# A change to a kernel

A Trainium2 kernel in raw Bass for eight cores. Each change is traced through the code before it is run; then its result is given, and at the end why.

## The inputs

From the reference program:

~~~python
kernel_name = 'mk_macaron_d1_jaxref_1024_eda2f7'
def setup_inputs(seed: int = 0):
    np.random.seed(seed)
    _w = jnp.asarray
    def _L0_attn_setup():
        import jax, jax.numpy as jnp
        import numpy as np
        from jax import lax
        D_MODEL = 1024
        N_HEADS = 8
        D_HEAD = 64
        D_INNER = N_HEADS * D_HEAD
        B, T = (4, 4096)
        LN_EPS = 1e-05
        NORM_EPS = 1e-12
        key = jax.random.key(seed)
        ks = jax.random.split(key, 6)
        s_proj = (2.0 / (D_MODEL + D_INNER)) ** 0.5
        x = jax.random.normal(ks[0], (B, T, D_MODEL), jnp.float32)
        Wq = jax.random.normal(ks[1], (D_MODEL, D_INNER), jnp.float32) * s_proj
        Wk = jax.random.normal(ks[2], (D_MODEL, D_INNER), jnp.float32) * s_proj
        Wv = jax.random.normal(ks[3], (D_MODEL, D_INNER), jnp.float32) * s_proj
        Wa = jax.random.normal(ks[4], (D_MODEL, D_INNER), jnp.float32) * s_proj
        ba = jnp.full((D_INNER,), 3.0, jnp.float32)
        Wo = jax.random.normal(ks[5], (D_INNER, D_MODEL), jnp.float32) * s_proj
        gamma = jnp.ones((D_MODEL,), jnp.float32)
        beta = jnp.zeros((D_MODEL,), jnp.float32)
        return {'x': x, 'Wq': Wq, 'Wk': Wk, 'Wv': Wv, 'Wa': Wa, 'ba': ba, 'Wo': Wo, 'gamma': gamma, 'beta': beta}
    _L0_attn_in = _L0_attn_setup()
    def _L0_ffn_setup():
        import jax, jax.numpy as jnp
        import numpy as np
        BS, L, D = (4, 2048, 1024)
        H, E, K = (8, 16, 2)
        HD = D // H
        I = 4096 // H
        key = jax.random.key(seed)
        ks = jax.random.split(key, 10)
        s = lambda k, shp, fan: jax.random.normal(k, shp, jnp.float32) / np.sqrt(fan)
        return {'x': jax.random.normal(ks[0], (BS, L, D), jnp.float32), 'Wm': s(ks[1], (D, D), D), 'bm': jnp.zeros((D,), jnp.float32), 'expert_emb': jax.random.normal(ks[2], (HD, E), jnp.float32), 'W1': s(ks[3], (E, HD, I), HD), 'b1': jnp.zeros((E, I), jnp.float32), 'W2': s(ks[4], (E, I, HD), I), 'b2': jnp.zeros((E, HD), jnp.float32), 'Wo': s(ks[5], (D, D), D), 'bo': jnp.zeros((D,), jnp.float32)}
    _L0_ffn_in = _L0_ffn_setup()
    _d = {
        "L0_attn_x": _L0_attn_in["x"],
        "L0_attn_Wq": _L0_attn_in["Wq"],
        "L0_attn_Wk": _L0_attn_in["Wk"],
        "L0_attn_Wv": _L0_attn_in["Wv"],
        "L0_attn_Wa": _L0_attn_in["Wa"],
        "L0_attn_ba": _L0_attn_in["ba"],
        "L0_attn_Wo": _L0_attn_in["Wo"],
        "L0_attn_gamma": _L0_attn_in["gamma"],
        "L0_attn_beta": _L0_attn_in["beta"],
        "L0_ffn_Wm": _L0_ffn_in["Wm"],
        "L0_ffn_bm": _L0_ffn_in["bm"],
        "L0_ffn_expert_emb": _L0_ffn_in["expert_emb"],
        "L0_ffn_W1": _L0_ffn_in["W1"],
        "L0_ffn_b1": _L0_ffn_in["b1"],
        "L0_ffn_W2": _L0_ffn_in["W2"],
        "L0_ffn_b2": _L0_ffn_in["b2"],
        "L0_ffn_Wo": _L0_ffn_in["Wo"],
        "L0_ffn_bo": _L0_ffn_in["bo"],
    }
    _x0 = _d["L0_attn_x"]
    _d["L0_attn_x"] = jax.random.normal(jax.random.fold_in(jax.random.key(seed), 1), (8, 4096, 1024), dtype=_x0.dtype)
    del _x0
    return _d
~~~

## The kernel

This version passes the check below. Parts that the changes do not touch are left out, as marked.

~~~python
import numpy as np
import ml_dtypes
from contextlib import ExitStack
import concourse.bass as bass
import concourse.mybir as mybir
from concourse.bass_utils import run_bass_kernel_spmd
F32 = mybir.dt.float32
BF16 = mybir.dt.bfloat16
I32 = mybir.dt.int32
AF = mybir.ActivationFunctionType
ALU = mybir.AluOpType
AX = mybir.AxisListType
D = 1024
T = 4096
NE = 16
H = 8
DI = 512
NB = 32
BPC = 4
NCH = NB // BPC
BS = 256
SUB = BPC * 128 * H
NX = (2 * SUB) // BS + NE - 1
NGRP = (NX + 3) // 4
LN_EPS = 1e-5
NORM_EPS_SQ = 1e-24
class Waiter:
    def __init__(self, eng):
        self.eng = eng
        self.seen = {}
    def wait_ge(self, sem, value):
        if value > 0 and self.seen.get(id(sem), 0) < value:
            self.eng.wait_ge(sem, value)
            self.seen[id(sem)] = value
class Ring:
    def __init__(self, slots):
        self.slots = slots
        self.count = 0
        self.slot = {}
        self.last = [None] * slots
    def take(self, key):
        i = self.count % self.slots
        before, self.last[i] = self.last[i], key
        self.slot[key] = i
        self.count += 1
        return i, before
PACK = 6
NWORD = (NX + PACK - 1) // PACK
class ExpertAddress:
    def __init__(self, eng, name, words, i, shift, size):
        self.eng = eng
        self.reg = eng.alloc_register(name)
        down = 4 * (i % PACK) - shift
        eng.reg_alu(self.reg, words[i // PACK], abs(down),
                    ALU.logical_shift_right if down >= 0 else ALU.logical_shift_left)
        eng.reg_alu(self.reg, self.reg, (NE - 1) << shift, ALU.bitwise_and)
        self.value = bass.RuntimeValue.of_register_unchecked(self.reg).with_bounds(
            min_val=0, max_val=(NE - 1) << shift)
        self.names = {eng.lower_val(self.value * size).name}
    def at(self, table, width):
        return table[:, bass.ds(self.value, width)]
    def used(self, instr):
        for a in instr.ins.ins:
            if isinstance(a, mybir.RegisterAccessPattern):
                self.names.add(a.regref)
        return instr
    def free(self):
        for n in sorted(self.names):
            self.eng.free_register(bass.RegisterHandle(n, self.eng.engine))
        self.eng.free_register(self.reg)
SEMS = """c_in w_wm w_w1 w_w2 w_wo w_t zx
xl0 xl1 xl2 xl3 xc0 xc1 xs0 xs1
xg0 xg1 xg2 xg3 yg0 yg1 yg2 sc0 sc1
ga0 ga1 ga2 ga3
p_wt p_we p_lb p_at p_h p_l p_rt p_rr p_et p_w1 p_y p_ct p_wo
a_xnT a_ex a_g a_cT
v_ini v_wt v_we v_st v_ln v_xn v_h v_r v_mb v_rt v_pos v_et v_xT v_y v_cm v_cb v_xo v_d v_dl w_rst w_rs2
tl0 tl1 tl2 tl3 tc0 tc1 ts0 ts1
q_tx q_z q_k q_n q_q q_v q_kt q_at q_o q_u q_wo
b_xT b_e b_sp b_sq b_kev b_nl b_eq b_ek b_sc b_v b_kT b_oT
u_ini u_ve u_rr u_ln b_r a_ln v_ve u_xn u_p u_pm u_n2 u_pk u_qt u_kt u_at u_sd u_uu u_su u_s2 u_x2
g_xr""".split()
def build_program():
    nc = bass.Bass("TRN2", target_bir_lowering=False)
    def din(name, shape, dt=F32):
        return nc.dram_tensor(name, shape, dt, kind="ExternalInput").ap()
    d_x = din("xin", [128, NB, D])
    d_wm = din("wm", [128, 8, D])
    d_wo = din("wo", [128, 8, D])
    d_w1 = din("w1", [4, 128, NE * 128])
    d_w2 = din("w2", [4, 128, NE * 128])
    d_emb = din("emb", [128, NE])
    d_b1 = din("b1", [128, 4, NE])
    d_b2 = din("b2", [1, NE * 128])
    d_bm = din("bm", [1, D])
    d_bmc = din("bmc", [128, H])
    d_bo = din("bo", [1, D])
    d_wq = din("wq", [128, 8, DI])
    d_wk = din("wk", [128, 8, DI])
    d_wv = din("wv", [128, 8, DI])
    d_wa = din("wa", [128, 8, DI])
    d_woa = din("woa", [128, 4, D])
    d_ba = din("ba", [128, 4])
    d_gamma = din("gamma", [128, 8])
    d_beta = din("beta", [128, 8])
    d_ident = din("ident", [128, 128], BF16)
    d_tri = din("tri", [128, 128], BF16)
    d_ones = din("ones", [128, 128], BF16)
    d_hmat = din("hmat", [128, 128], BF16)
    d_hilo = din("hilo", [2, 2])
    d_ce = din("ce", [128, NE])
    d_jv = din("jv", [128, 16])
    d_iob = din("iob", [1, 2, NWORD * PACK])
    d_rst = din("rst", [128, 512], BF16)
    d_rst128 = din("rst128", [128, 512], BF16)
    d_mask2 = din("mask2", [128, 2, 64], BF16)
    d_out = nc.dram_tensor("xo", [128, NB, D], F32, kind="ExternalOutput").ap()
    x1_d = nc.dram_tensor("x1_d", [128, NB, D], BF16).ap()
    x2_d = nc.dram_tensor("x2_d", [128, NB, D], BF16).ap()
    xd = [nc.dram_tensor(f"xd{i}", [NX * BS, 128], BF16).ap() for i in range(2)]
    yd = [nc.dram_tensor(f"yd{i}", [NX * BS, 128], BF16).ap() for i in range(3)]
    with ExitStack() as root:
        E = root.enter_context
        def sb(name, shape, dt):
            return E(nc.sbuf_tensor(name, shape, dt))
# ... lines 126 to 147 left out
        with ExitStack() as fs:
            F = fs.enter_context
            def fsb(name, shape, dt):
                return F(nc.sbuf_tensor(name, shape, dt))
# ... lines 152 to 156 left out
            xnT = fsb("xnT", [128, 8, 512], BF16)
            hs = [fsb(f"hs{i}", [128, BPC, D], BF16) for i in range(2)]
            xt = [fsb(f"xt{i}", [128, 4, 256], BF16) for i in range(4)]
            xT = [fsb(f"xT{i}", [128, 256], BF16) for i in range(3)]
# ... lines 161 to 181 left out
            ps_tp = F(nc.psum_tensor("ps_tp", [128, 2, 1024], BF16))
            ps_acc = F(nc.psum_tensor("ps_acc", [128, 2, 1024], F32))
            ps_y = F(nc.psum_tensor("ps_y", [128, 2, 512], F32))
# ... lines 185 to 191 left out
        with ExitStack() as asx:
            A = asx.enter_context
            def asb(name, shape, dt):
                return A(nc.sbuf_tensor(name, shape, dt))
# ... lines 196 to 213 left out
            vb = [asb(f"vb{i}", [128, 4, 512], BF16) for i in range(2)]
            kT = [asb(f"kT{i}", [128, 4, 128], BF16) for i in range(2)]
            at = [asb(f"at{i}", [128, 8, 128], BF16) for i in range(2)]
            oT = [asb(f"oT{i}", [128, 4, 128], BF16) for i in range(2)]
            st32 = asb("st32", [128, 4, 128], F32)
            stb = [asb(f"stb{i}", [128, 4, 128], BF16) for i in range(2)]
            su = asb("su", [128, 4, 64], F32)
            xr = [asb(f"xr{i}", [128, D], F32) for i in range(2)]
            x2s = [asb(f"x2s{i}", [128, D], BF16) for i in range(2)]
            tst = asb("tst", [128, 4, 2, 6], F32)
            tmv = asb("tmv", [128, 4, 2], F32)
            tr = asb("tr", [128, 6, 4], F32)
            rr = [asb(f"rr{i}", [128, 2, 4], F32) for i in range(3)]
            npm = [asb(f"npm{i}", [128, 4, 4], F32) for i in range(2)]
            dpe = [asb(f"dpe{i}", [128, 4, 4], F32) for i in range(2)]
            ee = [asb(f"ee{i}", [128, 3, 4, 4], F32) for i in range(2)]
            pj = A(nc.psum_tensor("pj", [128, 3, 512], F32))
            ps_t = A(nc.psum_tensor("ps_t", [128, 1024], BF16))
            ps_a = A(nc.psum_tensor("ps_a", [128, 2, 2, 4, 64], F32))
            ps_o = A(nc.psum_tensor("ps_o", [128, 4, 128], F32))
            ps_u = A(nc.psum_tensor("ps_u", [128, 4, 128], F32))
        s = {n: E(nc.semaphore(n + "_sem")) for n in SEMS}
        block = E(nc.Block())
        r_tp, r_acc, r_y, r_pj, r_t = Ring(2), Ring(2), Ring(2), Ring(3), Ring(1)
        def given_back(key):
            kind, n, i = key
            return {"WT": ("v_wt", n + 1), "WE": ("v_we", n + 1),
                    "AT": ("a_xnT", 4 * n + i + 1), "CT": ("a_cT", 4 * n + i + 1),
                    "ET": ("v_xT", NX * n + i + 1),
                    "H": ("v_h", 4 * n + i + 1), "W1": ("a_g", 4 * (NX * n + i) + 4),
                    "WO": ("v_xo", 4 * n + i + 1),
                    "L": ("v_st", n + 1), "RT": ("v_rt", n + 1), "RR": ("v_pos", n + 1),
                    "Y": ("v_y", NX * n + i + 1),
                    "TZ": ("b_e", 4 * n + i + 1), "TK": ("b_kev", 4 * n + i + 1),
                    "TN": ("u_n2", 4 * n + i + 1), "TQ": ("u_qt", 4 * n + i + 1),
                    "TV": ("b_v", 4 * n + i + 1), "TX": ("b_xT", 8 * n + 2 * i + 2),
                    "KT": ("b_kT", 4 * n + i + 1), "TO": ("u_x2", 8 * n + i + 1)}[kind]
        def steps(f):
            for t in range(-3, NCH + 2):
                yield [8 * f + c if 0 <= c < NCH else None for c in (t + 3, t + 2, t, t - 2)]
        LN_I = (2, 4, 6, 8)
        XN_I = (24, 25, 26, 27)
        AT_I = (0, 2, 4, 6)
        L_I, R_I, RT_I, RR_I = 8, 9, 16, 19
        CB_I = (23, 28, 33, 38)
        CT_I = (26, 31, 36, 41)
        CW_I = (28, 33, 38, 43)
        XO_I = (29, 34, 39, 44)
        XS_I = (30, 35, 40, 45)
        def ffn_done(W, f):
            W.wait_ge(s["v_xo"], 4 * NCH * (f + 1))
            W.wait_ge(s["xs0"], 16 * 2 * NCH * (f + 1))
            W.wait_ge(s["xs1"], 16 * 2 * NCH * (f + 1))
        def attention_done(W):
            W.wait_ge(s["u_x2"], 8 * NCH)
            W.wait_ge(s["ts0"], 16 * 2 * NCH)
            W.wait_ge(s["ts1"], 16 * 2 * NCH)
        @block.sync
        def _(e):
            W = Waiter(e)
            def load_experts(n, g):
                q = NGRP * n + g
                nb = min(4, NX - 4 * g)
                W.wait_ge(s["p_we"], 9)
                if q >= 4:
                    n0, g0 = divmod(q - 4, NGRP)
                    W.wait_ge(s["p_et"], NX * n0 + min(4 * g0 + 4, NX))
                W.wait_ge(s[f"sc{n % 2}"], 16 * 64 * (n // 2 + 1))
                e.dma_start(out=xt[q % 4][:, 0:nb, :],
                            in_=xd[n % 2][1024 * g:1024 * g + BS * nb, :].rearrange(
                                "(b p j) c -> p b (j c)", p=128, j=2)).then_inc(s[f"xg{q % 4}"], 16)
            def store_experts(n, g):
                q = NGRP * n + g
                nb = min(4, NX - 4 * g)
                W.wait_ge(s["v_y"], NX * n + min(4 * g + 4, NX))
                W.wait_ge(s["v_cb"], 4 * (n - 2))
                e.dma_start(out=yd[n % 3][1024 * g:1024 * g + BS * nb, :].rearrange(
                                "(b p j) c -> p b (j c)", p=128, j=2),
                            in_=ys[q % 3][:, 0:nb, :]).then_inc(s[f"yg{q % 3}"], 16)
            def ffn(f):
                half = [t[:].bitcast(BF16)[:, 0:D] for t in (xa if f else [])]
                xcv = [t[:].bitcast(BF16)[:, 0:D] if f else t[:] for t in xc]
                xov = [t[:] if f else t[:].bitcast(BF16)[:, 0:D] for t in xo]
                src = x2_d if f else d_x
                dst = d_out if f else x1_d
                e.dma_start(out=rst[:], in_=d_rst).then_inc(s["w_rst"], 16)
                e.dma_start(out=bmB[:], in_=d_bm.broadcast_to([128, D])).then_inc(s["w_rst"], 16)
                def load_blocks(n):
                    W.wait_ge(s["v_xn"], 4 * n)
                    for b in range(BPC):
                        e.dma_start(out=half[b] if f else xa[b][:],
                                    in_=src[:, 4 * (n % NCH) + b, :]).then_inc(s[f"xl{b}"], 16)
                load_blocks(NCH * f)
                for ln, a, ex, cb in steps(f):
                    if ex is not None:
                        load_experts(ex, 0)
                        load_experts(ex, 1)
                    for i in range(NX):
                        if ex is not None and i % 4 == 0:
                            if i // 4 + 2 < NGRP:
                                load_experts(ex, i // 4 + 2)
                            if i >= 4:
                                store_experts(ex, i // 4 - 1)
                        if ln is not None and i == 30 and (ln + 1) % NCH:
                            load_blocks(ln + 1)
                        if cb is not None and i in XS_I:
                            b = XS_I.index(i)
                            u = 4 * cb + b
                            W.wait_ge(s["v_xo"], u + 1)
                            e.dma_start(out=dst[:, 4 * (cb % NCH) + b, :],
                                        in_=xov[u % 2]).then_inc(s[f"xs{u % 2}"], 16)
                        if cb is not None:
                            for b in ((0, 1) if i == 12 else (2,) if i == XS_I[0] else (3,) if i == XS_I[1] else ()):
                                u = 4 * cb + b
                                W.wait_ge(s["v_xo"], u - 1)
                                W.wait_ge(s["v_ini"], 16)
                                e.dma_start(out=xcv[u % 2],
                                            in_=src[:, 4 * (cb % NCH) + b, :]).then_inc(s[f"xc{u % 2}"], 16)
                    if ex is not None:
                        store_experts(ex, NGRP - 1)
                W.wait_ge(s["xs0"], 16 * 2 * NCH * (f + 1))
                W.wait_ge(s["xs1"], 16 * 2 * NCH * (f + 1))
            def attention():
                ffn_done(W, 0)
                e.dma_start(out=rst128[:], in_=d_rst128).then_inc(s["w_rs2"], 16)
                for c in range(-3, NCH + 1):
                    for b in range(4):
                        if c + 3 < NCH and b == 2:
                            W.wait_ge(s["u_xn"], 4 * (c + 3))
                            for j in range(4):
                                e.dma_start(out=tx[j][:], in_=x1_d[:, 4 * (c + 3) + j, :]).then_inc(s[f"tl{j}"], 16)
                        if 0 <= c < NCH:
                            u = 4 * c + b
                            W.wait_ge(s["g_xr"], u - 1)
                            e.dma_start(out=txc[u % 2][:], in_=x1_d[:, u, :]).then_inc(s[f"tc{u % 2}"], 16)
                        u = 4 * c + b - 1
                        if 0 <= u < NB:
                            W.wait_ge(s["u_x2"], 2 * u + 2)
                            e.dma_start(out=x2_d[:, u, :], in_=x2s[u % 2][:]).then_inc(s[f"ts{u % 2}"], 16)
                W.wait_ge(s["ts0"], 16 * 2 * NCH)
                W.wait_ge(s["ts1"], 16 * 2 * NCH)
            for dst, src in [
                    (ident[:], d_ident), (tri[:], d_tri), (ones[:], d_ones), (hmat[:], d_hmat),
                    *((b1c[m][:], d_b1[:, m, :]) for m in range(4)), (hilo[:], d_hilo),
                    (ce[:], d_ce), (jv[:], d_jv), (iob[:], d_iob), (gam[:], d_gamma), (bet[:], d_beta),
                    (ba_raw[:], d_ba), (mask2[:], d_mask2),
                    (xo[0][0:2, :], d_b2[0:1, 0:D].broadcast_to([2, D])),
                    (xo[1][0:2, :], d_b2[0:1, D:2 * D].broadcast_to([2, D])),
                    (xc[0][0:2, :], d_bo.broadcast_to([2, D])), (xc[1][:, 0:H], d_bmc)]:
                e.dma_start(out=dst, in_=src).then_inc(s["c_in"], 16)
            ffn(0)
            attention()
            ffn(1)
        @block.gpsimd
        def _(e):
            W = Waiter(e)
            def scatter(n):
                W.wait_ge(s["zx"], 16 * 12)
                W.wait_ge(s["v_d"], n + 1)
                W.wait_ge(s["v_h"], 4 * n + 4)
                W.wait_ge(s["v_xT"], NX * (n - 1))
                for b in range(BPC):
                    for h in range(H):
                        for k in range(2):
                            e.indirect_dma_start(
                                out=xd[n % 2],
                                out_offset=bass.IndirectOffsetOnAxis(
                                    ap=pos[n % 5][:, k, 8 * b + h:8 * b + h + 1], axis=0),
                                in_=hs[n % 2][:, b, 128 * h:128 * (h + 1)],
                                in_offset=None).then_inc(s[f"sc{n % 2}"], 16)
            def gather(n):
                for j in range(3):
                    W.wait_ge(s[f"yg{j}"], 16 * (NGRP // 3) * (n + 1))
                for b in range(BPC):
                    u = 4 * n + b
                    W.wait_ge(s["v_cb"], u - 3)
                    for h in range(H):
                        for k in range(2):
                            e.indirect_dma_start(
                                out=gt[u % 4][:, h, k, :], out_offset=None, in_=yd[n % 3],
                                in_offset=bass.IndirectOffsetOnAxis(
                                    ap=pos[n % 5][:, k, 8 * b + h:8 * b + h + 1],
                                    axis=0)).then_inc(s[f"ga{u % 4}"], 16)
            def ffn(f):
                n0 = NCH * f
                for t in range(-1, NCH + 1):
                    if t + 1 < NCH:
                        scatter(n0 + t + 1)
                    if t >= 1:
                        gather(n0 + t - 1)
            e.dma_start(out=wm[:], in_=d_wm).then_inc(s["w_wm"], 16)
            e.dma_start(out=emb[:], in_=d_emb).then_inc(s["w_wm"], 16)
            for m in range(4):
                e.dma_start(out=w1[m][:], in_=d_w1[m]).then_inc(s["w_w1"], 16)
            for k in range(4):
                e.dma_start(out=w2[k][:], in_=d_w2[k]).then_inc(s["w_w2"], 16)
            e.dma_start(out=wo[:], in_=d_wo).then_inc(s["w_wo"], 16)
            ffn(0)
            ffn_done(W, 0)
            for dst, src in [(wa, d_wa), (wk, d_wk), (wq, d_wq), (wv, d_wv), (woa, d_woa)]:
                e.dma_start(out=dst[:], in_=src).then_inc(s["w_t"], 16)
            for u in range(NB):
                c, b = divmod(u, 4)
                W.wait_ge(s[f"tc{u % 2}"], 16 * (u // 2 + 1))
                W.wait_ge(s["u_rr"], 2 * (c + 1))
                W.wait_ge(s["u_x2"], 2 * (u - 1))
                e.tensor_scalar(out=xr[u % 2][:], in0=txc[u % 2][:], scalar1=rr[c % 3][:, 0, b:b + 1],
                                scalar2=rr[c % 3][:, 1, b:b + 1], op0=ALU.mult,
                                op1=ALU.add).then_inc(s["g_xr"], 1)
            attention_done(W)
            e.dma_start(out=wo[:], in_=d_wo).then_inc(s["w_wo"], 16)
            ffn(1)
        @block.tensor
        def _(e):
            W = Waiter(e)
            where = {}
            words = [e.alloc_register(f"pe_word{i}") for i in range(NWORD)]
            def mm(out, lhsT, rhs, start, stop):
                return e.matmul(out, lhsT, rhs, start=start, stop=stop, skip_group_check=True)
            def take(ring, key):
                slot, before = ring.take(key)
                if before is not None:
                    name, count = given_back(before)
                    W.wait_ge(s[name], count)
                return slot
            def we_transposes(k):
                p = take(r_tp, ("WT", k, 0))
                for h in range(H):
                    i = e.transpose(ps_tp[:, p, 128 * h:128 * (h + 1)], wm[:, k, 128 * h:128 * (h + 1)], ident[:])
                i.then_inc(s["p_wt"], 1)
            def logit_weights():
                W.wait_ge(s["c_in"], 16 * 20)
# ... lines 446 to 462 left out
            def expert_transposes(n, i):
                q = NGRP * n + i // 4
                W.wait_ge(s[f"xg{q % 4}"], 16 * (q // 4 + 1))
                p = take(r_tp, ("ET", n, i))
                e.transpose(ps_tp[:, p, 0:128], xt[q % 4][:, i % 4, 0:128], ident[:])
                e.transpose(ps_tp[:, p, 128:256], xt[q % 4][:, i % 4, 128:256],
                            ident[:]).then_inc(s["p_et"], 1)
# ... lines 470 to 494 left out
            def block_transposes(n, b):
                W.wait_ge(s["v_xn"], 4 * n + b + 1)
                p = take(r_tp, ("AT", n, b))
                for k in range(8):
                    i = e.transpose(ps_tp[:, p, 128 * k:128 * (k + 1)], xn[b][:, 128 * k:128 * (k + 1)], ident[:])
                i.then_inc(s["p_at"], 1)
            def block_h(n, b):
                W.wait_ge(s["a_xnT"], 4 * n + b + 1)
                p = take(r_acc, ("H", n, b))
                for k in range(8):
                    for half in range(2):
                        i = mm(ps_acc[:, p, 512 * half:512 * (half + 1)], xnT[:, k, 128 * b:128 * (b + 1)],
                               wm[:, k, 512 * half:512 * (half + 1)], k == 0, k == 7)
                i.then_inc(s["p_h"], 1)
            def chunk_logits(n):
                W.wait_ge(s["v_we"], 9)
                p = take(r_y, ("L", n, 0))
                for b in range(BPC):
                    for k in range(8):
                        i = mm(ps_y[:, p, 128 * b:128 * (b + 1)], xnT[:, k, 128 * b:128 * (b + 1)], we[:, k, :],
                               k == 0, k == 7)
                i.then_inc(s["p_l"], 1)
            def rank_totals(n):
                W.wait_ge(s["v_mb"], n + 1)
                p = take(r_y, ("RT", n, 0))
                mm(ps_y[:, p, :], ones[:], mb[:], True, True).then_inc(s["p_rt"], 1)
            def rank_in_block(n):
                p = take(r_y, ("RR", n, 0))
                mm(ps_y[:, p, :], tri[:], mb[:], True, True).then_inc(s["p_rr"], 1)
            def combined_transposes(n, b):
                u = 4 * n + b
                W.wait_ge(s["v_cb"], u + 1)
                p = take(r_tp, ("CT", n, b))
                for k in range(8):
                    i = e.transpose(ps_tp[:, p, 128 * k:128 * (k + 1)], cmb[u % 2][:, k, :], ident[:])
                i.then_inc(s["p_ct"], 1)
# ... lines 531 to 543 left out
            def ffn(f):
                for ln, a, ex, cb in steps(f):
                    if ex is not None:
                        W.wait_ge(s["v_et"], ex + 1)
                        e.reg_load(words, etp[ex % 3][:])
                        expert_transposes(ex, 0)
                        expert_transposes(ex, 1)
                        expert_up(ex, 0)
                    for i in range(NX):
                        if ex is not None:
                            if i + 2 < NX:
                                expert_transposes(ex, i + 2)
                            if i + 1 < NX:
                                expert_up(ex, i + 1)
                        if a is not None:
                            if i in AT_I:
                                block_transposes(a, AT_I.index(i))
                            if i - 1 in AT_I:
                                block_h(a, AT_I.index(i - 1))
                            if i == L_I:
                                chunk_logits(a)
                            if i == RT_I:
                                rank_totals(a)
                            if i == RR_I:
                                rank_in_block(a)
                        if cb is not None:
                            if i in CT_I:
                                combined_transposes(cb, CT_I.index(i))
                            if i in CW_I:
                                combined_out(cb, CW_I.index(i))
                        if ex is not None:
                            expert_down(ex, i)
            def features(c, kp):
                p = take(r_t, ("TX", c, kp))
                for j in range(2):
                    k = 2 * kp + j
                    for b in range(4):
                        W.wait_ge(s["u_xn"], 4 * c + b + 1)
                        i = e.transpose(ps_t[:, 512 * j + 128 * b:512 * j + 128 * (b + 1)],
                                        txn[b][:, 128 * k:128 * (k + 1)], ident[:])
                i.then_inc(s["q_tx"], 1)
            def project(kind, c, m, w, sem):
                W.wait_ge(s["b_xT"], 8 * c + 8)
                W.wait_ge(s["w_t"], 80)
                p = take(r_pj, (kind, c, m))
                for k in range(8):
                    i = mm(pj[:, p, :], w[:, k, 128 * m:128 * (m + 1)], txT[c % 2][:, k, :], k == 0, k == 7)
                i.then_inc(s[sem], 1)
            def norms(c, m):
                W.wait_ge(s["b_sq"], 4 * c + m + 1)
                p = take(r_pj, ("TN", c, m))
                mm(pj[:, p, :], hmat[:], ksq[m % 2][:], True, True).then_inc(s["q_n"], 1)
            def values(c, b):
                p = take(r_pj, ("TV", c, b))
                for k in range(8):
                    i = mm(pj[:, p, :], txT[c % 2][:, k, 128 * b:128 * (b + 1)], wv[:, k, :], k == 0, k == 7)
                i.then_inc(s["q_v"], 1)
# ... lines 601 to 637 left out
            def attention_out(u):
                c, b = divmod(u, 4)
                W.wait_ge(s["b_oT"], u + 1)
                for half in range(2):
                    p = take(r_pj, ("TO", c, 2 * b + half))
                    for m in range(4):
                        i = mm(pj[:, p, :], oT[u % 2][:, m, :], woa[:, m, 512 * half:512 * (half + 1)],
                               m == 0, m == 3)
                    i.then_inc(s["q_wo"], 1)
# ... lines 647 to 680 left out
        def _(e):
            W = Waiter(e)
            words = [e.alloc_register(f"act_word{i}") for i in range(NWORD)]
            def gelu(n, i):
                g = NX * n + i
                ad = ExpertAddress(e, f"act_x{g}", words, i, 0, 4)
                W.wait_ge(s["p_y"], g - 2)
                p = r_acc.slot[("W1", n, i)]
                for m in range(4):
                    W.wait_ge(s["p_w1"], 2 * g + 1 + m // 2)
                    ad.used(e.activation(out=hm[g % 3][:, m, :], in_=ps_acc[:, p, 256 * m:256 * (m + 1)],
                                         func=AF.Gelu, bias=ad.at(b1c[m], 1))).then_inc(s["a_g"], 1)
                ad.free()
            def ffn(f):
                for ln, a, ex, cb in steps(f):
                    if ex is not None:
                        W.wait_ge(s["v_et"], ex + 1)
                        e.reg_load(words, etp[ex % 3][:])
                        gelu(ex, 0)
                    for i in range(NX):
                        if ex is not None and i + 1 < NX:
                            gelu(ex, i + 1)
                        if a is not None:
                            if i in AT_I:
                                b = AT_I.index(i)
                                W.wait_ge(s["p_at"], 4 * a + b + 1)
                                W.wait_ge(s["p_l"], a)
                                e.copy(out=xnT[:, :, 128 * b:128 * (b + 1)],
                                       in_=ps_tp[:, r_tp.slot[("AT", a, b)], :].rearrange(
                                           "p (k t) -> p k t", k=8)).then_inc(s["a_xnT"], 1)
                            if i == R_I + 2:
                                W.wait_ge(s["v_dl"], a + 1)
                                e.activation(out=ra[:, 1, :], in_=ra[:, 0, :],
                                             func=AF.Exp).then_inc(s["a_ex"], 1)
                        if ln is not None and i == R_I + 2:
                            W.wait_ge(s["v_ve"], ln + 1)
                            e.activation(out=rstd[:], in_=rstd[:], func=AF.Ln).then_inc(s["a_ln"], 1)
                            W.wait_ge(s["a_ln"], 2 * ln + 1)
                            e.activation(out=rstd[:], in_=rstd[:], func=AF.Exp, scale=-0.5).then_inc(s["a_ln"], 1)
                        if cb is not None and i in CT_I:
                            b = CT_I.index(i)
                            u = 4 * cb + b
                            W.wait_ge(s["p_ct"], u + 1)
                            W.wait_ge(s["p_wo"], u - 1)
                            e.copy(out=cT[u % 2][:].rearrange("p k t -> p (k t)"),
                                   in_=ps_tp[:, r_tp.slot[("CT", cb, b)], :]).then_inc(s["a_cT"], 1)
            def attention():
                def rsqrt(n, dst, src):
                    W.wait_ge(s["u_ve"], n + 1)
                    W.wait_ge(s["b_r"], 2 * n)
                    e.activation(out=tr[:, 1, :], in_=src, func=AF.Ln).then_inc(s["b_r"], 1)
                    W.wait_ge(s["b_r"], 2 * n + 1)
                    e.activation(out=dst, in_=tr[:, 1, :], func=AF.Exp, scale=-0.5).then_inc(s["b_r"], 1)
# ... lines 734 to 832 left out
        def _(e):
            W = Waiter(e)
            done = {"v_ini": 0, "v_ln": 0, "v_r": 0, "u_ln": 0}
            def chain(instr, sem):
                instr.then_inc(s[sem], 1)
                done[sem] += 1
            def after(sem):
                W.wait_ge(s[sem], done[sem])
            def split_rows(dst, src):
                chain(e.tensor_copy(out=dst, in_=src), "v_ini")
                after("v_ini")
                chain(e.tensor_tensor(out=src, in0=src, in1=dst, op=ALU.subtract), "v_ini")
                after("v_ini")
                chain(e.tensor_scalar_mul(out=src, in0=src, scalar1=hilo[:, 1:2]), "v_ini")
                after("v_ini")
                chain(e.scalar_tensor_tensor(out=dst, in0=dst, scalar=hilo[:, 0:1], in1=src, op0=ALU.mult,
                                             op1=ALU.add), "v_ini")
# ... lines 850 to 860 left out
                chain(e.tensor_tensor(out=bml[:].rearrange("p (h t) -> p h t", h=H), in0=src, in1=hi,
                                      op=ALU.subtract), "v_ini")
            def logit_weights():
                for k in range(8):
                    W.wait_ge(s["p_wt"], k + 1)
                    W.wait_ge(s["p_we"], k - 1)
                    e.tensor_copy(out=wmT[k % 2], in_=ps_tp[:, r_tp.slot[("WT", k, 0)], :]).then_inc(s["v_wt"], 1)
                    W.wait_ge(s["p_we"], k + 1)
                    e.tensor_copy(out=we[:, k, :],
                                  in_=ps_y[:, r_y.slot[("WE", k, 0)], 0:128]).then_inc(s["v_we"], 1)
                W.wait_ge(s["p_we"], 9)
                e.tensor_copy(out=lbB[:], in_=ps_y[:, r_y.slot[("WE", 8, 0)], 0:128]).then_inc(s["v_we"], 1)
            def expert_in(n, i):
                g = NX * n + i
                W.wait_ge(s["p_et"], g + 1)
                W.wait_ge(s["p_w1"], 2 * (g - 2))
                e.tensor_copy(out=xT[g % 3][:],
                              in_=ps_tp[:, r_tp.slot[("ET", n, i)], 0:256]).then_inc(s["v_xT"], 1)
            def expert_out(n, i):
                g = NX * n + i
                q = NGRP * n + i // 4
                W.wait_ge(s["p_y"], g + 1)
                W.wait_ge(s[f"yg{q % 3}"], 16 * (q // 3))
                e.tensor_copy(out=ys[q % 3][:, i % 4, :],
                              in_=ps_y[:, r_y.slot[("Y", n, i)], 0:256]).then_inc(s["v_y"], 1)
            def ln_stats(f, n, b):
                if b == 0:
                    W.wait_ge(s["v_xn"], 4 * n)
                W.wait_ge(s[f"xl{b}"], 16 * (n + 1))
                src = xa[b][:].bitcast(BF16)[:, 0:D] if f else xa[b][:]
                for j in range(2):
                    chain(e.bn_stats(out=stats[:, b, j, :], in_=src[:, 512 * j:512 * (j + 1)]), "v_ln")
            def ln_var(n):
                after("v_ln")
                for b in range(BPC):
                    chain(e.bn_aggr(out=mv[:, b, :], in_=stats[:, b, :, :]), "v_ln")
                after("v_ln")
                W.wait_ge(s["a_ln"], 2 * n)
                e.tensor_scalar_add(out=rstd[:], in0=mv[:, :, 1], scalar1=LN_EPS).then_inc(s["v_ve"], 1)
            def ln_apply(f, n, b):
                W.wait_ge(s["a_ln"], 2 * n + 2)
                W.wait_ge(s["p_at"], 4 * (n - 1) + b + 1)
                W.wait_ge(s["p_we"], 9)
                src = xa[b][:].bitcast(BF16)[:, 0:D] if f else xa[b][:]
                e.tensor_scalar(out=xn[b][:], in0=src, scalar1=mv[:, b, 0:1], scalar2=rstd[:, b:b + 1],
                                op0=ALU.subtract, op1=ALU.mult).then_inc(s["v_xn"], 1)
            def h_out(n, b):
                W.wait_ge(s["p_h"], 4 * n + b + 1)
                W.wait_ge(s["w_rst"], 32 * (n // NCH + 1))
                W.wait_ge(s[f"sc{n % 2}"], 16 * 64 * (n // 2))
                e.tensor_tensor(out=hs[n % 2][:, b, :], in0=ps_acc[:, r_acc.slot[("H", n, b)], :], in1=bmB[:],
                                op=ALU.add).then_inc(s["v_h"], 1)
            lg, ex_ = ra[:, 0, :], ra[:, 1, :]
            def by_expert(t):
                return t.rearrange("p (g x) -> p g x", x=NE)
            def over(t):
                return t[:, :, None].broadcast_to([128, 32, NE])
            mx, kx, m2, k2, s1 = (r32[:, j, :] for j in range(5))
            cnt_nb, csum, base = (r16[:, j, :] for j in range(3))
            ceb = ce[:, None, :].broadcast_to([128, 32, NE])
            mbe = mb[:].rearrange("p (x g) -> p g x", g=32)
            def routing(n, part):
                g1, g2 = gate[n % 5][:, 0, :], gate[n % 5][:, 1, :]
                if part == 0:
                    after("v_r")
                    W.wait_ge(s["v_et"], n)
                    W.wait_ge(s["p_l"], n + 1)
                    e.tensor_tensor(out=lg.rearrange("p (b c) -> p b c", b=BPC),
                                    in0=ps_y[:, r_y.slot[("L", n, 0)], :].rearrange("p (b c) -> p b c", b=BPC),
                                    in1=lbB[:, None, :].broadcast_to([128, BPC, 128]),
                                    op=ALU.add).then_inc(s["v_st"], 1)
                    W.wait_ge(s["v_st"], n + 1)
                    chain(e.tensor_reduce(out=mx, in_=by_expert(lg), axis=AX.X, op=ALU.max), "v_r")
                if part == 1:
                    after("v_r")
                    e.tensor_tensor(out=by_expert(lg), in0=by_expert(lg), in1=over(mx),
                                    op=ALU.subtract).then_inc(s["v_dl"], 1)
                    W.wait_ge(s["v_dl"], n + 1)
                    chain(e.scalar_tensor_tensor(out=by_expert(key[:]), in0=by_expert(lg), scalar=0.0, in1=ceb,
                                                 op0=ALU.is_ge, op1=ALU.mult), "v_r")
                if part == 2:
                    after("v_r")
                    chain(e.tensor_reduce(out=kx, in_=by_expert(key[:]), axis=AX.X, op=ALU.max), "v_r")
                    after("v_r")
                    W.wait_ge(s["v_pos"], n)
                    chain(e.tensor_tensor(out=by_expert(m12[:, 0, :]), in0=by_expert(key[:]), in1=over(kx),
                                          op=ALU.is_equal), "v_r")
                if part == 3:
                    after("v_r")
                    W.wait_ge(s["a_ex"], n + 1)
                    chain(e.scalar_tensor_tensor(out=lg, in0=m12[:, 0, :], scalar=-2.0, in1=ex_, op0=ALU.mult,
                                                 op1=ALU.add), "v_r")
                    chain(e.tensor_reduce(out=s1, in_=by_expert(ex_), axis=AX.X, op=ALU.add), "v_r")
                    after("v_r")
                    chain(e.tensor_reduce(out=m2, in_=by_expert(lg), axis=AX.X, op=ALU.max), "v_r")
                if part == 4:
                    after("v_r")
                    chain(e.tensor_tensor(out=by_expert(lg), in0=by_expert(lg), in1=over(m2),
                                          op=ALU.subtract), "v_r")
# ... lines 960 to 962 left out
                if part == 5:
                    after("v_r")
                    chain(e.tensor_reduce(out=k2, in_=by_expert(key[:]), axis=AX.X, op=ALU.max), "v_r")
                    after("v_r")
                    chain(e.tensor_tensor(out=by_expert(m12[:, 1, :]), in0=by_expert(key[:]), in1=over(k2),
# ... lines 968 to 986 left out
                if part == 9:
# ... lines 988 to 991 left out
                    after("v_r")
                    chain(e.tensor_reduce(out=cnt_nb, in_=cmp3, axis=AX.X, op=ALU.add), "v_r")
                if part == 10:
                    after("v_r")
                    chain(e.tensor_tensor_scan(out=csum, data0=ones[:, 0:NE], data1=cnt_nb, initial=0.0,
                                               op0=ALU.mult, op1=ALU.add), "v_r")
                    after("v_r")
                    chain(e.tensor_tensor(out=base, in0=csum, in1=cnt_nb, op=ALU.subtract), "v_r")
                    after("v_r")
                    W.wait_ge(s["v_rt"], n + 1)
                    ex3 = excl[:].rearrange("p (x g) -> p x g", g=32)
                    chain(e.scalar_tensor_tensor(out=ex3, in0=base[:, :, None].broadcast_to([128, NE, 32]),
                                                 scalar=float(BS), in1=ex3, op0=ALU.mult, op1=ALU.add), "v_r")
                if part == 11:
                    after("v_r")
                    W.wait_ge(s["p_rr"], n + 1)
                    e.tensor_tensor(out=posf[:], in0=ps_y[:, r_y.slot[("RR", n, 0)], :], in1=excl[:],
                                    op=ALU.add).then_inc(s["v_pos"], 1)
                    W.wait_ge(s["v_pos"], n + 1)
                    for k in range(2):
                        chain(e.tensor_tensor(out=by_expert(ra[:, k, :]), in0=by_expert(m12[:, k, :]),
                                              in1=posf[:].rearrange("p (x g) -> p g x", g=32),
                                              op=ALU.mult), "v_r")
                if part == 12:
                    after("v_r")
                    W.wait_ge(s["v_cb"], 4 * (n - 4))
                    with nc.allow_low_precision(reason="sums of whole numbers below 2 ** 14"):
                        e.tensor_reduce(out=pos[n % 5][:].rearrange("p k g -> p (k g)"),
                                        in_=ra[:].rearrange("p k (g x) -> p (k g) x", x=NE), axis=AX.X,
                                        op=ALU.add).then_inc(s["v_d"], 1)
                    W.wait_ge(s["v_d"], n + 1)
                    chain(e.tensor_tensor(out=etf, in0=csum[0:1, None, :].broadcast_to([1, NWORD * PACK, NE]),
                                          in1=iob[:, 0, :, None].broadcast_to([1, NWORD * PACK, NE]), op=ALU.is_le), "v_r")
                if part == 13:
                    W.wait_ge(s["v_d"], n + 1)
                    after("v_r")
                    chain(e.tensor_reduce(out=ete, in_=etf, axis=AX.X, op=ALU.add), "v_r")
                    after("v_r")
                    W.wait_ge(s["p_y"], NX * (n - 2))
                    W.wait_ge(s["a_g"], 4 * NX * (n - 2))
                    chain(e.scalar_tensor_tensor(out=ete, in0=ete, scalar=float(NE - 1), in1=iob[:, 1, :],
                                                 op0=ALU.min, op1=ALU.mult), "v_r")
                    after("v_r")
                    with nc.allow_low_precision(reason="sums of whole numbers below 2 ** 24"):
                        e.tensor_reduce(out=etp[n % 3][:], in_=ete.rearrange("p (w j) -> p w j", j=PACK),
                                        axis=AX.X, op=ALU.add).then_inc(s["v_et"], 1)
            def combine(n, b, part):
                u = 4 * n + b
                gsel = [gate[n % 5][:, k, 8 * b:8 * b + 8, None].broadcast_to([128, 8, 128]) for k in range(2)]
                t = gt[u % 4]
                if part == 0:
                    W.wait_ge(s[f"ga{u % 4}"], 256 * (u // 4 + 1))
                    W.wait_ge(s["v_cb"], u)
                    W.wait_ge(s["p_ct"], u - 1)
                    e.tensor_tensor(out=cm1[:], in0=t[:, :, 0, :], in1=gsel[0], op=ALU.mult).then_inc(s["v_cm"], 1)
                    e.tensor_tensor(out=cmb[u % 2][:], in0=t[:, :, 1, :], in1=gsel[1],
                                    op=ALU.mult).then_inc(s["v_cm"], 1)
                else:
                    W.wait_ge(s["v_cm"], 2 * u + 2)
                    e.tensor_tensor(out=cmb[u % 2][:], in0=cmb[u % 2][:], in1=cm1[:],
                                    op=ALU.add).then_inc(s["v_cb"], 1)
            def block_out(f, n, b):
                u = 4 * n + b
                W.wait_ge(s["p_wo"], u + 1)
                W.wait_ge(s[f"xc{u % 2}"], 16 * (u // 2 + 1))
                W.wait_ge(s[f"xs{u % 2}"], 16 * (u // 2))
                e.scalar_tensor_tensor(
                    out=xo[u % 2][:] if f else xo[u % 2][:].bitcast(BF16)[:, 0:D],
                    in0=ps_acc[:, r_acc.slot[("WO", n, b)], :], scalar=0.5,
                    in1=xc[u % 2][:].bitcast(BF16)[:, 0:D] if f else xc[u % 2][:],
                    op0=ALU.mult, op1=ALU.add).then_inc(s["v_xo"], 1)
            def ffn(f):
                for ln, a, ex, cb in steps(f):
                    if ex is not None:
                        expert_in(ex, 0)
                        expert_in(ex, 1)
                    for i in range(NX):
                        if ex is not None and i + 2 < NX:
                            expert_in(ex, i + 2)
                        if a is not None:
                            if i - 1 in AT_I:
                                h_out(a, AT_I.index(i - 1))
                            if 0 <= i - R_I < 14:
                                routing(a, i - R_I)
                        if cb is not None:
                            if i in CB_I:
                                combine(cb, CB_I.index(i), 0)
                            if i - 1 in CB_I:
                                combine(cb, CB_I.index(i - 1), 1)
                            if i in XO_I:
                                block_out(f, cb, XO_I.index(i))
                        if ln is not None:
                            if i in LN_I:
                                ln_stats(f, ln, LN_I.index(i))
                            if i == LN_I[3] + 1:
                                ln_var(ln)
                            if i in XN_I:
                                ln_apply(f, ln, XN_I.index(i))
                        if ex is not None:
                            expert_out(ex, i)
            def token_stats(c):
# ... lines 1093 to 1105 left out
            def token_mid(c):
                W.wait_ge(s["b_r"], 4 * c + 2)
                r1 = tr[:, 2, :]
                chain(e.tensor_tensor(out=tr[:, 5, :], in0=tmv[:, :, 1], in1=r1, op=ALU.mult), "u_ln")
                after("u_ln")
                chain(e.tensor_tensor(out=tr[:, 5, :], in0=tr[:, 5, :], in1=r1, op=ALU.mult), "u_ln")
                after("u_ln")
                e.tensor_scalar_add(out=tr[:, 3, :], in0=tr[:, 5, :], scalar1=LN_EPS).then_inc(s["u_ve"], 1)
# ... lines 1114 to 1128 left out
            def state(u):
                c, b = divmod(u, 4)
                sc = ee[c % 2]
                W.wait_ge(s["q_u"], u + 1)
                W.wait_ge(s["b_sc"], 3 * (c + 1))
                W.wait_ge(s["u_su"], 2 * u)
                for r in (0, 64):
                    e.tensor_tensor(out=su[r:r + 64, :, :], in0=ps_u[r:r + 64, :, r:r + 64],
                                    in1=sc[r:r + 64, 2, :, b:b + 1].broadcast_to([64, 4, 64]),
                                    op=ALU.mult).then_inc(s["u_uu"], 1)
                W.wait_ge(s["u_s2"], u)
                e.tensor_tensor(out=st32[:], in0=st32[:], in1=sc[:, 1, :, b:b + 1].broadcast_to([128, 4, 128]),
                                op=ALU.mult).then_inc(s["u_sd"], 1)
                W.wait_ge(s["u_sd"], u + 1)
# ... lines 1143 to 1154 left out
            def token_out(u):
                c, b = divmod(u, 4)
                W.wait_ge(s["g_xr"], u + 1)
                W.wait_ge(s[f"ts{u % 2}"], 16 * (u // 2))
                for half in range(2):
                    W.wait_ge(s["q_wo"], 2 * u + half + 1)
                    e.tensor_tensor(out=x2s[u % 2][:, 512 * half:512 * (half + 1)],
                                    in0=pj[:, r_pj.slot[("TO", c, 2 * b + half)], :],
                                    in1=xr[u % 2][:, 512 * half:512 * (half + 1)],
                                    op=ALU.add).then_inc(s["u_x2"], 1)
# ... lines 1165 to 1240 left out
def _prep_shared(inputs):
    f32 = np.float32
    bf = ml_dtypes.bfloat16
    A = np.ascontiguousarray
    def a(name):
        return np.asarray(inputs[name], f32)
# ... lines 1247 to 1279 left out
def kernel(**inputs):
# ... lines 1281 to 1284 left out
    for c in range(8):
        m = dict(shared)
        m["xin"] = np.ascontiguousarray(x[c].reshape(NB, 128, D).transpose(1, 0, 2))
        in_maps.append(m)
    res = run_bass_kernel_spmd(nc, in_maps, core_ids=list(range(8)))
    outs = []
    for r in res.results:
        outs.append(np.asarray(r["xo"]).transpose(1, 0, 2).reshape(T, D))
    return np.stack(outs, axis=0).astype(np.float32)
~~~

## The check

Each version is built for the chip and then run in the instruction-level simulator with its race detector on. The run must end, and the outputs must be finite and agree with the reference within bounds. A version can fail by a data race, a semaphore race, a deadlock, NaN or inf, wrong values, a read of memory that it has not written, or a refusal by the build. The simulator fills memory that was never written with NaN and refuses most reads of bytes that still belong to an earlier tile.

## Change 1, to the kernel above

~~~diff
--- before.py
+++ after.py
@@ -70,8 +70,7 @@
         self.eng.free_register(self.reg)
 SEMS = """c_in w_wm w_w1 w_w2 w_wo w_t zx
 xl0 xl1 xl2 xl3 xc0 xc1 xs0 xs1
-xg0 xg1 xg2 xg3 yg0 yg1 yg2 sc0 sc1
-ga0 ga1 ga2 ga3
+xg0 xg1 xg2 xg3 yg0 yg1 yg2 in0 in1 in2
 p_wt p_we p_lb p_at p_h p_l p_rt p_rr p_et p_w1 p_y p_ct p_wo
 a_xnT a_ex a_g a_cT
 v_ini v_wt v_we v_st v_ln v_xn v_h v_r v_mb v_rt v_pos v_et v_xT v_y v_cm v_cb v_xo v_d v_dl w_rst w_rs2
@@ -260,6 +259,20 @@
         CW_I = (28, 33, 38, 43)
         XO_I = (29, 34, 39, 44)
         XS_I = (30, 35, 40, 45)
+        first_scatter, first_gather = {}, {}
+        j = 0
+        for f in range(2):
+            for t in range(-1, NCH + 1):
+                if t + 1 < NCH:
+                    first_scatter[NCH * f + t + 1] = j
+                    j += 16 * BPC
+                if t >= 1:
+                    for b in range(BPC):
+                        first_gather[4 * (NCH * f + t - 1) + b] = j
+                        j += 16
+        def landed(W, j):
+            for i in range(max(0, j - 2), j + 1):
+                W.wait_ge(s[f"in{i % 3}"], 16 * (i // 3 + 1))
         def ffn_done(W, f):
             W.wait_ge(s["v_xo"], 4 * NCH * (f + 1))
             W.wait_ge(s["xs0"], 16 * 2 * NCH * (f + 1))
@@ -278,7 +291,7 @@
                 if q >= 4:
                     n0, g0 = divmod(q - 4, NGRP)
                     W.wait_ge(s["p_et"], NX * n0 + min(4 * g0 + 4, NX))
-                W.wait_ge(s[f"sc{n % 2}"], 16 * 64 * (n // 2 + 1))
+                landed(W, first_scatter[n] + 63)
                 e.dma_start(out=xt[q % 4][:, 0:nb, :],
                             in_=xd[n % 2][1024 * g:1024 * g + BS * nb, :].rearrange(
                                 "(b p j) c -> p b (j c)", p=128, j=2)).then_inc(s[f"xg{q % 4}"], 16)
@@ -372,28 +385,34 @@
                 W.wait_ge(s["v_d"], n + 1)
                 W.wait_ge(s["v_h"], 4 * n + 4)
                 W.wait_ge(s["v_xT"], NX * (n - 1))
+                j = first_scatter[n]
                 for b in range(BPC):
                     for h in range(H):
                         for k in range(2):
+                            W.wait_ge(s[f"in{j % 3}"], 16 * (j // 3))
                             e.indirect_dma_start(
                                 out=xd[n % 2],
                                 out_offset=bass.IndirectOffsetOnAxis(
                                     ap=pos[n % 5][:, k, 8 * b + h:8 * b + h + 1], axis=0),
                                 in_=hs[n % 2][:, b, 128 * h:128 * (h + 1)],
-                                in_offset=None).then_inc(s[f"sc{n % 2}"], 16)
+                                in_offset=None).then_inc(s[f"in{j % 3}"], 16)
+                            j += 1
             def gather(n):
                 for j in range(3):
                     W.wait_ge(s[f"yg{j}"], 16 * (NGRP // 3) * (n + 1))
                 for b in range(BPC):
                     u = 4 * n + b
                     W.wait_ge(s["v_cb"], u - 3)
+                    j = first_gather[u]
                     for h in range(H):
                         for k in range(2):
+                            W.wait_ge(s[f"in{j % 3}"], 16 * (j // 3))
                             e.indirect_dma_start(
                                 out=gt[u % 4][:, h, k, :], out_offset=None, in_=yd[n % 3],
                                 in_offset=bass.IndirectOffsetOnAxis(
                                     ap=pos[n % 5][:, k, 8 * b + h:8 * b + h + 1],
-                                    axis=0)).then_inc(s[f"ga{u % 4}"], 16)
+                                    axis=0)).then_inc(s[f"in{j % 3}"], 16)
+                            j += 1
             def ffn(f):
                 n0 = NCH * f
                 for t in range(-1, NCH + 1):
@@ -907,7 +926,8 @@
             def h_out(n, b):
                 W.wait_ge(s["p_h"], 4 * n + b + 1)
                 W.wait_ge(s["w_rst"], 32 * (n // NCH + 1))
-                W.wait_ge(s[f"sc{n % 2}"], 16 * 64 * (n // 2))
+                if n >= 2:
+                    landed(W, first_scatter[n - 2] + 63)
                 e.tensor_tensor(out=hs[n % 2][:, b, :], in0=ps_acc[:, r_acc.slot[("H", n, b)], :], in1=bmB[:],
                                 op=ALU.add).then_inc(s["v_h"], 1)
             lg, ex_ = ra[:, 0, :], ra[:, 1, :]
@@ -1040,7 +1060,7 @@
                 gsel = [gate[n % 5][:, k, 8 * b:8 * b + 8, None].broadcast_to([128, 8, 128]) for k in range(2)]
                 t = gt[u % 4]
                 if part == 0:
-                    W.wait_ge(s[f"ga{u % 4}"], 256 * (u // 4 + 1))
+                    landed(W, first_gather[u] + 15)
                     W.wait_ge(s["v_cb"], u)
                     W.wait_ge(s["p_ct"], u - 1)
                     e.tensor_tensor(out=cm1[:], in0=t[:, :, 0, :], in1=gsel[0], op=ALU.mult).then_inc(s["v_cm"], 1)
~~~

### Trace

1. Hunks in order.
 - `SEMS`: `sc0 sc1 ga0..ga3` leave; `in0 in1 in2` arrive (net three fewer).
 - New tables `first_scatter`, `first_gather` and helper `landed(W, j)`.
 - `load_experts`: wait on `sc{n%2}` becomes `landed(W, first_scatter[n] + 63)`; guards the read of `xd[n % 2]`.
 - `scatter`: each DMA waits `in{j%3} >= 16*(j//3)` and increments `in{j%3}`; touches `hs`, `pos`, `xd`.
 - `gather`: the same; touches `gt`, `pos`, `yd`.
 - `h_out`: wait becomes `landed` for chunk `n - 2`, from n = 2; guards the write of `hs[n % 2]`.
 - `combine` part 0: wait becomes `landed(W, first_gather[u] + 15)`; guards the read of `gt[u % 4]`.

2. Constants. SUB = 4*128*8 = 4096, NX = 8192/256 + 15 = 47, NGRP = 12, NCH = 8. A scatter issues 4*8*2 = 64 DMAs, matching `j += 16 * BPC`. A gather of one block issues 8*2 = 16, matching `j += 16`.

3. Does the table follow the issue order of the gpsimd stream? That stream runs `if t + 1 < NCH: scatter(n0 + t + 1)` and then `if t >= 1: gather(n0 + t - 1)`, for t from -1 to 8, once per `f`. The table loop has the same range and the same two tests in the same order. First trips: t=-1 gives scatter 0 at j = 0..63; t=0 gives scatter 1 at 64..127; t=1 gives scatter 2 at 128..191 and gather 0 at 192..255 (u=0 at 192, u=3 at 240). A middle trip, t=6: scatter 7 at 128 + 5*128 = 768..831, gather 5 at 832..895. Then gather 6 at 896..959 and gather 7 at 960..1023. The second `f` starts with scatter 8 at 1024, and the last gather, n = 15, ends at 2047. The indices are consecutive, with no gap or repeat.

4. Does the local `j` clash in `gather`? `for j in range(3)` serves the `yg` waits and ends before `j = first_gather[u]` is set for each block. In `scatter`, `j` is assigned before use. `landed` takes `j` as a parameter. The outer loop leaves `f`, `t`, `b`, `j` in `build_program`, but the printed functions that use these names bind them as parameters or locals. No clash in printed lines.

5. Can two DMAs share one semaphore in flight? The Trainium skill's DMA page warns that with two in flight, early engine completions of the later one can fill the count of the earlier. Here DMA j first waits `in{j%3} >= 16*(j//3)`. For j=0,1,2 the value is 0 and `Waiter` skips it, each on its own semaphore. For j=3 the wait is `in0 >= 16`, met only by all sixteen increments of j=0. For j=500 it is `in2 >= 2656`, and semaphore 2 has earlier indices 2, 5, ..., 497, which are 166 DMAs, 166*16 = 2656. For j=2047 it is `in1 >= 10912`, from 682 predecessors. The stated count is the whole count issued so far on that semaphore, so at most one DMA is outstanding on it and no partial count stands in for a full one.

6. Does `landed` cover everything up to j? It waits on i = j-2, j-1, j, which hit all three residues, each for `16*(i//3 + 1)`. For j=63: i=61 is `in1 >= 336`, i=62 is `in2 >= 336`, i=63 is `in0 >= 352`. Semaphore 0 holds j=0,3,..,63, which is 22 DMAs = 352; semaphores 1 and 2 each hold 21 = 336. All 64 are covered exactly. Completion order among the three DMAs in flight is not assumed, since each residue is waited for separately.

7. Can later increments confuse a slow waiter? Sync may wait for `in0 >= 352` while gpsimd goes on to j=66. That only raises the value; the crossing of 352 needs j=63 finished, because j=66 cannot be issued before gpsimd sees `in0 >= 352`. The increments form one ordered chain with no clear in the printed lines, so a threshold has one meaning. `Waiter.seen` is per engine and skips only thresholds already met.

8. The consumers. `load_experts(0, g)` waits for j ≤ 63; `load_experts(7, g)` for 768+63 = 831: all of scatter 7. `h_out(2, b)` waits for scatter 0 before rewriting `hs[0]`; the removed wait was 16*64*(2//2) = 1024, one full chunk on that parity. For n=3 it was also 1024 and the new one is scatter 1. For n=0 and 1 the removed value was 0, so skipping is equivalent. At n=8, `first_scatter[6] + 63` covers the last user of `hs[0]` of that index. `combine(0, 0, 0)` waits for 192+15 = 207, `combine` at u=63 for 2032+15 = 2047.

9. Reuse guarded indirectly. `gt[u % 4]` is rewritten after `v_cb >= u - 3`, so combine of u-4 is over. `pos[n % 5]` is rewritten after `v_cb >= 4*(n-4)`: combines through chunk n-5 are done, and each waited through `landed` on its gathers, which have larger indices than that chunk's scatter. `xd[n % 2]` is rewritten after `v_xT >= NX*(n-1)`, so every expert of chunk n-2 was transposed from `xt` and hence loaded. `yd[n % 3]` is rewritten after `v_cb >= 4*(n-2)`, past the combine of chunk n-3 and so past its gathers. None of these lines lost a wait.

10. Can the new gpsimd waits deadlock? Each is satisfied by a DMA already issued, which needs nothing further from any engine; gpsimd's other waits stand in the same places. Sync, vector and tensor wait for the same DMAs as before. For example, scatter 2 waits `v_xT >= 47`, fed by chunk 0's experts, fed by scatter 0 (j ≤ 63), already issued. Gather 0 waits for `yg` of chunk 0, which does not require scatter 3. The pacing delays completion but adds no backward edge.

11. Phase change. `ffn_done` waits for `v_xo >= 32`; vector's last combine waited for j=1023, which covers every scatter and gather of the phase. `hs` and `gt` are therefore free when the attention buffers overlay them.

12. Operands and counts. The `indirect_dma_start` operands are unchanged; only the wait and the increment target differ, still by 16. Final values: `in0` and `in1` 683*16 = 10928, `in2` 682*16 = 10912. Whether a semaphore has a ceiling below that the Trainium skill does not say; the former largest of these was `sc`, 16*64*8 = 8192. No printed line sets a limit.

13. Are the old names still used? The printed uses in `load_experts`, `scatter`, `gather`, `h_out`, `combine` are all replaced. The left-out lines (`prologue`, `state` and others) cannot be inspected for `sc` or `ga`; the verdict does not rest on them.

14. Weighing: no fault found. The riskiest new access is the read of `gt[u % 4]` in `combine` under semaphores shared by scatters and gathers; it is closed by `landed(W, first_gather[u] + 15)` together with the per-DMA wait `in{j % 3} >= 16 * (j // 3)`. The forecast is that the version will pass, with a small remainder for the larger semaphore values and unseen uses.

Verdict before the run: it passes the check (chance of passing: 88 in 100).

### Result

The version passed the check. It also gave the right result on a Trainium2 chip.

## Why change 1 passed

A near version failed with a semaphore race:

~~~text
SemaphoreRace: Pool (I-1330) waits for semaphore $122 sc0_sem >= 16, which can be met by Pool (I-1325) (incremented it to 16) and also by Pool (I-1329) (incremented it to 48): on hardware the wait may pass after either.
~~~

From that version to this one (the hunks that bear on the fault; 4 others are left out):

~~~diff
--- before.py
+++ after.py
@@ -261,4 +260,18 @@
         XO_I = (29, 34, 39, 44)
         XS_I = (30, 35, 40, 45)
+        first_scatter, first_gather = {}, {}
+        j = 0
+        for f in range(2):
+            for t in range(-1, NCH + 1):
+                if t + 1 < NCH:
+                    first_scatter[NCH * f + t + 1] = j
+                    j += 16 * BPC
+                if t >= 1:
+                    for b in range(BPC):
+                        first_gather[4 * (NCH * f + t - 1) + b] = j
+                        j += 16
+        def landed(W, j):
+            for i in range(max(0, j - 2), j + 1):
+                W.wait_ge(s[f"in{i % 3}"], 16 * (i // 3 + 1))
         def ffn_done(W, f):
             W.wait_ge(s["v_xo"], 4 * NCH * (f + 1))
@@ -368,10 +381,4 @@
         def _(e):
             W = Waiter(e)
-            behind = []
-            def three_on_their_way(sem, count):
-                if len(behind) >= 3:
-                    back, landed = behind[-3]
-                    W.wait_ge(s[back], landed)
-                behind.append((sem, count))
             def scatter(n):
                 W.wait_ge(s["zx"], 16 * 12)
@@ -379,8 +386,9 @@
                 W.wait_ge(s["v_h"], 4 * n + 4)
                 W.wait_ge(s["v_xT"], NX * (n - 1))
+                j = first_scatter[n]
                 for b in range(BPC):
                     for h in range(H):
                         for k in range(2):
-                            three_on_their_way(f"sc{n % 2}", 16 * (64 * (n // 2) + 16 * b + 2 * h + k + 1))
+                            W.wait_ge(s[f"in{j % 3}"], 16 * (j // 3))
                             e.indirect_dma_start(
                                 out=xd[n % 2],
@@ -388,5 +396,6 @@
                                     ap=pos[n % 5][:, k, 8 * b + h:8 * b + h + 1], axis=0),
                                 in_=hs[n % 2][:, b, 128 * h:128 * (h + 1)],
-                                in_offset=None).then_inc(s[f"sc{n % 2}"], 16)
+                                in_offset=None).then_inc(s[f"in{j % 3}"], 16)
+                            j += 1
             def gather(n):
                 for j in range(3):
@@ -395,12 +404,14 @@
                     u = 4 * n + b
                     W.wait_ge(s["v_cb"], u - 3)
+                    j = first_gather[u]
                     for h in range(H):
                         for k in range(2):
-                            three_on_their_way(f"ga{u % 4}", 16 * (16 * (u // 4) + 2 * h + k + 1))
+                            W.wait_ge(s[f"in{j % 3}"], 16 * (j // 3))
                             e.indirect_dma_start(
                                 out=gt[u % 4][:, h, k, :], out_offset=None, in_=yd[n % 3],
                                 in_offset=bass.IndirectOffsetOnAxis(
                                     ap=pos[n % 5][:, k, 8 * b + h:8 * b + h + 1],
-                                    axis=0)).then_inc(s[f"ga{u % 4}"], 16)
+                                    axis=0)).then_inc(s[f"in{j % 3}"], 16)
+                            j += 1
             def ffn(f):
                 n0 = NCH * f
~~~

The easiest place to break was the throttle itself: three indirect DMAs in flight, and a wait that must name one of them. The line that keeps it right is `W.wait_ge(s[f"in{j % 3}"], 16 * (j // 3))` before each DMA, paired with `.then_inc(s[f"in{j % 3}"], 16)`. The value waited for is everything already issued on that semaphore, so no later DMA can supply part of it. `landed` then waits on all three semaphores.

The near version also meant to keep three in flight, but counted them on one semaphore. `three_on_their_way` before the fourth scatter waited `sc0` >= 16 while the first three all incremented `sc0_sem`. The message says exactly that: the wait can be met by I-1325 (to 16) and also by I-1329 (to 48); at 16 a DMA, the count of 48 makes I-1329 the third scatter. Indices 0, 1 and 2 now go to `in0`, `in1` and `in2`.

The deciding rule is on the DMA page of the Trainium skill and in the message: with two DMAs in flight on one semaphore, an intermediate count does not tell which has landed. The page reports stale data on trn2 from it; no chip run of the near version is shown.

The trace in hindsight. The forecast was right, and for the right reason. Step 5 decided it, by showing one outstanding DMA per semaphore; steps 6 and 7 close the consumers.

Step 10 is false in "Sync, vector and tensor wait for the same DMAs as before". `landed` covers every lower index. `load_experts(2, g)` now waits for indices 0 to 191, 192 DMAs, where `sc0` covered the 128 of scatters 0 and 2; combine of u = 0 waits for 208, formerly 16. No cycle follows, since all of them are issued earlier on the same Pool stream.

The run settles two doubts: step 12's count of 10928 is accepted, and step 13's left-out lines do not break on the removed names.

To carry over. When DMAs are throttled to a fixed number in flight, check that every increment on a semaphore that a wait does not count is ordered after the wait or after the increments that it counts, and that a consumer is ordered after every DMA of its own data, here by `landed`, which waits on every semaphore of the rotation.
